# A change to a kernel

A Trainium2 kernel in raw Bass. Each change is traced through the code before it is run; then its result is given, and at the end why.

## The inputs

From the reference program:

~~~python
kernel_name = 'mk_prb_d1_jaxref_r8_616b84'
~~~

The reference program's inputs, by name, type and shape:

~~~text
L0_attn_x: float32 [4, 512, 128]
L0_attn_w_qkv: float32 [384, 128]
L0_attn_w_proj: float32 [128, 128]
L0_attn_b_proj: float32 [128]
L0_attn_rel_bias_table: float32 [32, 16]
L0_ffn_q_nw: float32 [255, 128]
L0_ffn_q_nb: float32 [255]
L0_ffn_q_w1: float32 [256, 128, 16]
L0_ffn_q_b1: float32 [256, 16]
L0_ffn_q_w2: float32 [256, 16, 128]
L0_ffn_q_b2: float32 [256, 128]
L0_ffn_k_nw: float32 [255, 128]
L0_ffn_k_nb: float32 [255]
L0_ffn_k_w1: float32 [256, 128, 16]
L0_ffn_k_b1: float32 [256, 16]
L0_ffn_k_w2: float32 [256, 16, 128]
L0_ffn_k_b2: float32 [256, 128]
L0_ffn_v_nw: float32 [255, 128]
L0_ffn_v_nb: float32 [255]
L0_ffn_v_w1: float32 [256, 128, 16]
L0_ffn_v_b1: float32 [256, 16]
L0_ffn_v_w2: float32 [256, 16, 128]
L0_ffn_v_b2: float32 [256, 128]
L0_ffn_f_nw: float32 [255, 128]
L0_ffn_f_nb: float32 [255]
L0_ffn_f_w1: float32 [256, 128, 16]
L0_ffn_f_b1: float32 [256, 16]
L0_ffn_f_w2: float32 [256, 16, 128]
L0_ffn_f_b2: float32 [256, 128]
~~~

## The kernel

This version passes the check below. Parts that the changes do not touch are left out, as marked.

~~~python
from contextlib import ExitStack
import concourse.bass as bass
from concourse import mybir
F32 = mybir.dt.float32
F32R = mybir.dt.float32r
BF16 = mybir.dt.bfloat16
I32 = mybir.dt.int32
ALU = mybir.AluOpType
ACT = mybir.ActivationFunctionType
X = mybir.AxisListType.X
P = 128
NB, NS = 4, 512
KT = NS // P
NT = NB * KT
H, D = 16, 8
HG = 4
HR = P // HG
NG = H // HG
BUCKETS = 32
SAT = 96
WIN = P + 2 * SAT
STRIP = 2 * NS - P
LEAVES, LW, NODES = 256, 16, 256
LB = P // LW
BLK = LEAVES // LB
TILES = NT + BLK
GT = 4
LOGIT_BANKS = (2, 3, 4, 5, 6, 7, 0, 1)
GROUPS = TILES // GT
GPS = GROUPS // NG
NTREE = 3
TF = 3
ROW = P + 1
WROW = 2 * P + 1
U = HG * KT
LAG = 4
SLOTS = U + LAG
WEIGH_AT = 5
STAGES = [(1, "x0"), (3, "h0"), (5, "m0"), (6, "x1"), (8, "y0"), (9, "h1"), (11, "m1"), (13, "x2"), (15, "y1"),
          (17, "h2"), (18, "m2"), (19, "y2")]
EPS_LN, EPS_SD = 1e-5, 1e-5
LOWEST = -3.0e38
C_ID, C_LQ, C_LK, C_HEAD, C_ONE, C_LEAF, C_B8, C_T, C_REV, C_N = 0, 128, 129, 130, 134, 138, 139, 171, 219, 347
CREDIT = {"ks": 1, "km": 1, "max": 2, "acc": 1, "osb": 1, "pv": 8, "p2": 17, "ot": 1, "pr": 1, "at": 1, "ex": 2,
          "yl": 1, "hr": 1, "hh": 1, "hm": 1, "mk": 1, "yy": 1, "st": 16,
          "f_xs": 2, "f_h": 2, "f_hr": 2, "f_hm": 2, "f_y": 2, "f_yl": 2, "f_st0": 16, "f_st1": 16}
FG = 4
F_PE = "x0 x1 h0 m0 x2 h1 m1 x3 y0 h2 m2 y1 h3 m3 y2 y3".split()
F_DVE = "x0 x1 x2 m0 x3 m1 y0 m2 y1 m3 y2 y3".split()
def window(kt):
    return max(0, P * kt - SAT), min(NS, P * kt + P + SAT)
def stages(tree, g, at):
    return [] if tree is None else [(what[0], GPS * g + int(what[1])) for slot_, what in STAGES if slot_ == at]
def backward(a):
    (step, n), (one, cols) = a.ap
    return bass.AP(tensor=a.tensor, offset=a.offset + one * (cols - 1), ap=[[step, n], [-one, cols]])
def build(nc, x, wq, wk, wv, wp, bp, table, onehot, cf, cb, nw, nb, wl, b2, out):
    bias_hi = nc.dram_tensor("bias_hi", [H, 2 * NS], F32).ap()
    bias_lo = nc.dram_tensor("bias_lo", [H, 2 * NS], F32).ap()
    bias_bf = nc.dram_tensor("bias_bf", [H, 2 * NS], BF16).ap()
    xs = [nc.dram_tensor(f"xs{t}", [TILES * P, ROW], F32).ap() for t in range(2)]
    ys = [nc.dram_tensor(f"ys{t}", [TILES * P, P], F32).ap() for t in range(NTREE)]
    ctx = ExitStack()
    with ctx:
        def sb(name, shape, dt=F32):
            return ctx.enter_context(nc.sbuf_tensor(name, shape, dt))
        xnT = sb("xnT", [P, NB * NS])
        u_hi = sb("u_hi", [P, H, WIN], F32R)
        u_lo = sb("u_lo", [P, H, WIN], F32R)
        strip = sb("strip", [P, H, STRIP], BF16)
        qs = sb("qs", [P, 2, NS], F32R)
        km = sb("km", [P, 2, HG, NS], F32R)
        ks = sb("ks", [P, NS])
        pt = sb("pt", [P, 2, HG, NS])
        osb = sb("osb", [P, NS])
        v_all = sb("v_all", [P, NT, P])
        v_aug = sb("v_aug", [P, 2, KT, HG, HR])
        mx = sb("mx", [P, KT, P])
        att = sb("att", [P, KT, P])
        attT = sb("attT", [P, NS])
        acc = sb("acc", [P, NT, P])
        wq_s = sb("wq_s", [P, NG, P])
        wk_s = sb("wk_s", [P, NG, P])
        wv_s = sb("wv_s", [P, P])
        wp_s = sb("wp_s", [P, P])
        rc = sb("rc", [P, KT, HG])
        far = sb("far", [P, 2, H])
        cst = sb("cst", [P, C_N])
        rev_r = sb("rev_r", [P, P], F32R)
        cbt = sb("cbt", [P, 2, P], BF16)
        xr = sb("xr", [P, NT, ROW])
        yt = sb("yt", [P, NTREE, NT, P])
        xl = sb("xl", [P, 2, GT, ROW])
        wt = sb("wt", [P, 2, GT, WROW])
        xTs = sb("xTs", [P, GT, P])
        hr = sb("hr", [P, GT, P])
        hm = sb("hm", [P, GT, P])
        yl = sb("yl", [P, GT, P])
# ... lines 99 to 101 left out
        st = sb("st", [P, 8, NT])
        whole = sb("whole", [P, NT + BLK], I32)
        sm = sb("sm", [P, 5, TILES])
        flat = lambda a: a.rearrange("p a b -> p (a b)")
        t1, t2, t3 = flat(pt[:, 0]), flat(pt[:, 1]), flat(yt[:, 0])
        xn2T = flat(yt[:, 1])
        end = strip[:].rearrange("p a b -> p (a b)").bitcast(F32)
        tok = lambda a: a.rearrange("p (t c) -> p t c", c=P)
        f_hi = km[0:H, 0, 0:2].rearrange("p a b -> p (a b)")
        f_lo = km[0:H, 0, 2:4].rearrange("p a b -> p (a b)")
        f_bf = attT[0:H, :].bitcast(BF16)
        bpb = att[:, 0, :]
        tab_s = osb[0:BUCKETS, 0:H]
        b_ex, b_pT = (ks[:], flat(mx[:])), (osb[:], attT[:])
        f_wt = end[:, 0:FG * GT * WROW].rearrange("p (q t c) -> p q t c", q=FG, c=WROW)
        f_xl = end[:, FG * GT * WROW:FG * GT * (WROW + ROW)].rearrange("p (q t c) -> p q t c", q=FG, c=ROW)
        f_xTs, f_hr, f_hm, f_yl = (tuple(pt[:, k // 2, k % 2 * 2 + i].rearrange("p (t c) -> p t c", c=P)
                                         for i in range(2)) for k in range(4))
        ps = ctx.enter_context(nc.psum_tensor("ps", [P, 8, NS], F32))
        OB, WB = 4, 6
        BB = {"x": 5, "h": 5, "m": 7, "y": 7}
        PJ = (1, 0)
        bank = lambda i: ps[:, i, :]
        S = {n: ctx.enter_context(nc.semaphore(n)) for n in (
            "d_x d_c d_w d_u d_b d_f d_z d_n d_sc z_mx "
            "sl tick rt_in rt_out ones ln_sub ln_sq ln_out xT_ps xT_sb tab_ps tab_sb v_ps v_sb lg bit oh5 rk rt id wsc "
# ... lines 128 to 131 left out
        LD = [S["ld0"], S["ld1"]]
        FX, FW = ([S[f"{n}{q}"] for q in range(FG)] for n in ("fx", "fw"))
        FST = [S["f_st0"], S["f_st1"]]
        block = ctx.enter_context(nc.Block())
        def f_weights(eng, m, q, tiles):
            for k in tiles:
                e = eng.value_load(ew[0:1, bass.ds(m * GT + (TF * TILES + k), 1)], min_val=0, max_val=4 * BLK - 1)
                eng.dma_start(f_wt[:, q, k, :], wl[bass.ds(e, 1), :, :].rearrange("a p c -> p (a c)")).then_inc(FW[q], 16)
        @block.sync
        def _(sp):
            for n, k in CREDIT.items():
                sp.sem_inc(S[n], k)
            sp.dma_start(acc[:], x.rearrange("b (t p) c -> p (b t) c", p=P)).then_inc(S["d_x"], 16)
            sp.dma_start(cst[:], cf).then_inc(S["d_c"], 16)
            sp.dma_start(cbt[:], cb).then_inc(S["d_c"], 16)
            for i, t in enumerate((xTs, hr)):
                sp.dma_start(flat(t[0:BUCKETS]), onehot[:, i * NS:(i + 1) * NS]).then_inc(S["d_f"], 16)
            sp.dma_start(tab_s, table).then_inc(S["d_f"], 16)
            sp.dma_start(bpb, bass.AP(tensor=bp.tensor, offset=0, ap=[[0, P], [1, P]])).then_inc(S["d_w"], 16)
# ... lines 151 to 170 left out
            for dst, tab in ((u_hi, bias_hi), (u_lo, bias_lo)):
                sp.dma_start(dst[:].bitcast(F32), bass.AP(tensor=tab.tensor, offset=NS - P - SAT,
                                                          ap=[[1, P], [2 * NS, H], [1, WIN]])).then_inc(S["d_u"], 16)
            sp.dma_start(strip[:], bass.AP(tensor=bias_bf.tensor, offset=0,
                                           ap=[[1, P], [2 * NS, H], [1, STRIP]])).then_inc(S["d_u"], 16)
            def load(t, m, par, n):
                for k in range(GT):
                    e = sp.value_load(ew[0:1, bass.ds(n * GT + k, 1)], min_val=0, max_val=4 * BLK - 1)
                    sp.dma_start(wt[:, par, k, :], wl[bass.ds(e, 1), :, :].rearrange("a p c -> p (a c)")).then_inc(LD[par], 16)
                sp.dma_start(xl[:, par], xs[t % 2][bass.ds(m * GT * P, GT * P), :].rearrange("(t p) c -> p t c", p=P)
                             ).then_inc(LD[par], 16)
            def store(t, m, n):
                sp.wait_ge(S["yl"], n + 1 + CREDIT["yl"])
                sp.dma_start(ys[t][bass.ds(m * GT * P, GT * P), :].rearrange("(t p) c -> p t c", p=P), yl[:]
                             ).then_inc(S["st"], 16)
            def tree(t, n0, following):
                with sp.Fori(0, GROUPS // 2 - 1) as i:
                    for par in range(2):
# ... lines 189 to 198 left out
            def f_rows(m, q):
                sp.dma_start(f_xl[:, q], xs[TF % 2][bass.ds(m * GT * P, GT * P), :].rearrange("(t p) c -> p t c", p=P)
                             ).then_inc(FX[q], 16)
# ... lines 202 to 205 left out
            for t in range(NTREE):
                tree(t, t * GROUPS, t + 1 if t + 1 < NTREE else None)
            sp.wait_ge(S["max"], U * NB * NG + CREDIT["max"])
            sp.dma_start(end[:, 0:NODES], nw[:, TF, :]).then_inc(S["d_n"], 16)
            sp.dma_start(end[:, NODES:2 * NODES], bass.AP(tensor=nb.tensor, offset=TF * NODES, ap=[[0, P], [1, NODES]])
# ... lines 211 to 217 left out
            def f_store(m, q):
                sp.wait_ge(S["f_yl"], m + 1 + CREDIT["f_yl"])
                sp.dma_start(ys[0][bass.ds(m * GT * P, GT * P), :].rearrange("(t p) c -> p t c", p=P), f_yl[q % 2]
                             ).then_inc(FST[q % 2], 16)
# ... lines 222 to 231 left out
            for b in range(NB):
                sp.wait_ge(S[f"g_o{b}"], 16 * KT)
                sp.dma_start(out[b].rearrange("(t p) c -> p t c", p=P), acc[:, b * KT:(b + 1) * KT, :]).then_inc(S["d_out"], 16)
            sp.wait_ge(S["d_out"], 16 * NB)
        @block.gpsimd
        def _(pool):
            pool.memset(flat(mx[:]), 0.0).then_inc(S["z_mx"], 1)
            pool.memset(xr[:, :, P:ROW], 0.0).then_inc(S["ones"], 1)
            pool.memset(v_aug[:].rearrange("p a b c d -> p (a b c d)"), 1.0).then_inc(S["ones"], 1)
            def scatter(t):
                pool.wait_ge(S["sl"], t + 1)
                if t >= 2:
                    pool.wait_ge(S["mk"], GROUPS * (t - 1) + CREDIT["mk"])
                for k in range(NT):
                    pool.indirect_dma_start(out=xs[t % 2][:, :], out_offset=bass.IndirectOffsetOnAxis(ap=slot[:, t, k:k + 1], axis=0),
                                            in_=xr[:, k, :], in_offset=None).then_inc(S["d_sc"], 16)
                pool.wait_ge(S["d_sc"], 16 * NT * (t + 1))
            def fetch(dst, src, idx, op, done):
                pool.indirect_dma_start(out=dst, out_offset=None, in_=src[:, :],
                                        in_offset=bass.IndirectOffsetOnAxis(ap=idx, axis=0), compute_op=op).then_inc(done, 16)
            def gather_b2(t):
                for k in range(NT):
                    fetch(yt[:, t, k, :], b2, leaf[:, t, k:k + 1], ALU.bypass, S["g_b"])
            def gather(t):
                pool.wait_ge(S["g_b"], 16 * NT * (t + 1))
                pool.wait_ge(S["st"], 16 * GROUPS * (t + 1) + CREDIT["st"])
                for k in range(NT):
                    fetch(yt[:, t, k, :], ys[t], slot[:, t, k:k + 1], ALU.add, S["g_y"])
                pool.wait_ge(S["g_y"], 16 * NT * (t + 1))
            pool.wait_ge(S["d_z"], 32)
            scatter(0)
            scatter(1)
            pool.wait_ge(S["id"], NTREE)
            gather_b2(0)
            gather_b2(1)
# ... lines 267 to 280 left out
        def _(dve):
            V = nc.vector
            count = [0]
            def then(ins):
                count[0] += 1
                ins.then_inc(S["dv"], 1)
                dve.wait_ge(S["dv"], count[0])
            col = lambda c, n=1: cst[:, c:c + n]
            lg_bank = lambda k: bank(k).rearrange("p (t n) -> p t n", n=NODES)
            def norm(src, dst, k, diff, sq):
                then(V.tensor_reduce(st[:, k, :], src, X, ALU.add))
                then(V.tensor_scalar(st[:, k, :], st[:, k, :], -1.0 / P, None, ALU.mult))
                V.tensor_tensor(diff, src, st[:, k, :].unsqueeze(2).to_broadcast([P, NT, P]), ALU.add).then_inc(S["ln_sub"], 1)
                dve.wait_ge(S["ln_sq"], k // 2 + 1)
                then(V.tensor_reduce(st[:, k + 1, :], sq, X, ALU.add))
            def inverse_root(k, nth):
                v, r, e = st[:, k, :], st[:, 6, :], st[:, 7, :]
                dve.wait_ge(S["rt_in"], nth)
                dve.wait_ge(S["rt_out"], nth)
                then(V.reciprocal(r, st[:, 5, :]))
                then(V.tensor_tensor(e, r, r, ALU.mult))
                then(V.tensor_tensor(e, e, v, ALU.mult))
                then(V.tensor_scalar(e, e, -0.5, 1.5, ALU.mult, ALU.add))
                then(V.tensor_tensor(v, r, e, ALU.mult))
            dve.wait_ge(S["d_x"], 16)
            norm(acc[:], None, 0, tok(t1), tok(t2))
            V.tensor_scalar(st[:, 1, :], st[:, 1, :], 1.0 / P, EPS_LN, ALU.mult, ALU.add).then_inc(S["rt_in"], 1)
            inverse_root(1, 1)
            V.tensor_tensor(tok(t1), tok(t1), st[:, 1, :].unsqueeze(2).to_broadcast([P, NT, P]), ALU.mult).then_inc(S["ln_out"], 1)
            dve.wait_ge(S["ln_out"], 1)
            norm(tok(t1), None, 2, tok(t3), tok(t2))
            V.tensor_scalar(st[:, 3, :], st[:, 3, :], 1.0 / (P - 1), None, ALU.mult).then_inc(S["rt_in"], 1)
            dve.wait_ge(S["rt_out"], 2)
            then(V.tensor_scalar(st[:, 6, :], st[:, 5, :], 1e-18, None, ALU.max))
            then(V.reciprocal(st[:, 6, :], st[:, 6, :]))
            then(V.tensor_tensor(st[:, 6, :], st[:, 6, :], st[:, 3, :], ALU.mult))
            then(V.tensor_tensor(st[:, 6, :], st[:, 6, :], st[:, 5, :], ALU.add))
            V.tensor_scalar(st[:, 3, :], st[:, 6, :], 0.5, EPS_SD, ALU.mult, ALU.add).then_inc(S["rt_in"], 1)
            inverse_root(3, 3)
            V.tensor_tensor(xr[:, :, 0:P], tok(t3), st[:, 3, :].unsqueeze(2).to_broadcast([P, NT, P]), ALU.mult).then_inc(S["ln_out"], 1)
            dve.wait_ge(S["tab_ps"], 1)
            rev = ps[0:H, WB - 1:WB + 1, :]
# ... lines 323 to 329 left out
            V.tensor_copy(rev_r[:], col(C_REV, P)).then_inc(S["wsc"], 1)
            V.tensor_scalar(wq_s[:], wq_s[:], float(D) ** -0.5, None, ALU.mult).then_inc(S["wsc"], 1)
            V.tensor_tensor(acc[:], acc[:], bpb.unsqueeze(1).to_broadcast([P, NT, P]), ALU.add).then_inc(S["wsc"], 1)
            dve.wait_ge(S["ones"], 2)
            def route(t, nbv, bits, work):
# ... lines 335 to 377 left out
                V.tensor_tensor(rows, bank(0).rearrange("p (t n) -> p t n", n=BLK),
                                c(1).unsqueeze(1).to_broadcast([P, NT, BLK]), ALU.add).then_inc(S["rt"], 1)
                dve.wait_ge(S["rt"], t + 1)
                then(V.tensor_tensor(rows, rows, here, ALU.mult))
                then(V.tensor_reduce(st[:, 5, :], rows, X, ALU.add))
                V.tensor_copy(slot[:, t, :], st[:, 5, :])
                if t:
                    dve.wait_ge(S["d_sc"], 16 * NT * t)
                V.tensor_copy(xr[:, :, P], whole[:, 0:NT]).then_inc(S["sl"], 1)
                past = wb[:, 62 * NT:62 * NT + TILES * BLK].rearrange("p (t n) -> p t n", n=BLK)
                then(V.tensor_tensor(past, c(3).unsqueeze(1).to_broadcast([P, TILES, BLK]),
# ... lines 389 to 400 left out
            def split_q(n, par):
                dve.wait_ge(S["h"], 2 * n + 2)
                V.scalar_tensor_tensor(qs[:, par], qs[:, par].bitcast(F32), col(C_LQ), bank(PJ[0]), ALU.mult, ALU.add
                                       ).then_inc(S["qs"], 1)
            def split_k(n, par):
                dve.wait_ge(S["h"], 2 * n + 1)
                dve.wait_ge(S["km"], HG * n + 1)
                V.scalar_tensor_tensor(ks[:], ks[:], col(C_LK), bank(PJ[1]), ALU.mult, ALU.add).then_inc(S["ks"], 1)
                dve.wait_ge(S["ks"], n + 1 + CREDIT["ks"])
                for j in range(HG):
                    V.tensor_scalar(km[:, par, j], ks[:], col(C_HEAD + j), col(C_ONE + j), ALU.mult, ALU.add
                                    ).then_inc(S["km"], 1)
            def row_max(n, g, u):
                qt, j = divmod(u, HG)
                dve.wait_ge(S["p1"], U * n + u + 1)
                dve.sem_inc(S["tick"], 1)
                b0 = P * qt
                V.tensor_tensor_reduce(out=bank(u % 2), in0=bank(u % 2), in1=strip[:, HG * g + j, b0:b0 + NS],
                                       scale=1.0, scalar=LOWEST, op0=ALU.add, op1=ALU.max,
                                       accum_out=mx[:, qt, HR * j + 24:HR * j + 25]).then_inc(S["max"], 1)
            def sub_max(n, par):
                dve.wait_ge(S["mt"], n + 1)
                V.tensor_tensor(qs[:, par], qs[:, par].bitcast(F32), bank(WB), ALU.subtract).then_inc(S["qs2"], 1)
            def normalise(n, b, g):
                dve.wait_ge(S["ot"], n + 1 + CREDIT["ot"])
                if g == 0:
                    dve.wait_ge(S["at"], b + CREDIT["at"])
                o = bank(WB).rearrange("p (t j r) -> p t j r", t=KT, r=HR)
                V.reciprocal(rc[:], o[:, :, :, D]).then_inc(S["rc"], 1)
                dve.wait_ge(S["rc"], n + 1)
                a = att[:, :, g * HG * D:(g + 1) * HG * D].rearrange("p t (j d) -> p t j d", d=D)
                V.tensor_tensor(a, o[:, :, :, 0:D], rc[:].unsqueeze(3).to_broadcast([P, KT, HG, D]), ALU.mult
                                ).then_inc(S["norm"], 1)
            def add_out(b):
                dve.wait_ge(S["pr"], b + 1 + CREDIT["pr"])
                a = acc[:, bass.ds(b * KT, KT), :]
                V.tensor_tensor(a, a, bank(WB).rearrange("p (t c) -> p t c", c=P), ALU.add).then_inc(S["acc"], 1)
            def stage(k, n):
                if k == "m":
                    dve.wait_ge(S["mk"], n + 1 + CREDIT["mk"])
                    dve.wait_ge(S["hr"], n + 1 + CREDIT["hr"])
                    dve.wait_ge(S["yy"], n + CREDIT["yy"])
                    V.scalar_tensor_tensor(flat(hm[:]), bank(BB[k]), col(C_LEAF), flat(hr[:]), ALU.is_equal, ALU.mult
                                           ).then_inc(S["hm"], 1)
                elif k == "y":
                    dve.wait_ge(S["yy"], n + 1 + CREDIT["yy"])
                    dve.wait_ge(S["st"], 16 * n + CREDIT["st"])
                    V.tensor_copy(flat(yl[:]), bank(BB[k])).then_inc(S["yl"], 1)
            def step(b, g, nxt, tree):
                n = b * NG + g
                par = g % 2
                sub_max(n, par)
                if nxt:
                    split_k(n + 1, 1 - par)
                    split_q(n + 1, 1 - par)
                if g > 0:
                    normalise(n - 1, b, g - 1)
                for slot_ in range(SLOTS):
                    if slot_ >= LAG and nxt:
                        row_max(n + 1, nxt[1], slot_ - LAG)
                    for k, i in stages(tree, g, slot_):
                        stage(k, tree * GROUPS + i)
                if g == NG - 1:
                    normalise(n, b, g)
                    add_out(b)
            dve.wait_ge(S["d_u"], 48)
            split_k(0, 0)
            split_q(0, 0)
            dve.wait_ge(S["d_z"], 32)
            for u in range(U):
                row_max(0, 0, u)
            with dve.Fori(0, NTREE) as b:
                for g in range(NG):
                    step(b, g, (b, g + 1) if g + 1 < NG else (b + 1, 0), b)
            for g in range(NG):
                step(NB - 1, g, (NB - 1, g + 1) if g + 1 < NG else None, None)
            for i in range(NT + 3):
                if i < NT:
                    dve.wait_ge(S["s_ps"], i + 1)
                    V.tensor_reduce(st[:, 6, i:i + 1], bank(i % 2), X, ALU.max, negate=True).then_inc(S["s_mx"], 1)
                if i >= 3:
                    r = i - 3
                    dve.wait_ge(S["o_ps"], r + 1)
                    then(V.reciprocal(st[:, 7, r:r + 1], st[:, 5, r:r + 1]))
                    V.scalar_tensor_tensor(xr[:, r, 0:P], ps[:, OB + r % KT, 0:P], st[:, 7, r:r + 1],
                                           xr[:, r, 0:P], ALU.mult, ALU.add).then_inc(S["y_sb"], 1)
            dve.wait_ge(S["y_sb"], NT)
            V.tensor_tensor(acc[:], acc[:], xr[:, :, 0:P], ALU.add).then_inc(S["y_add"], 1)
            dve.wait_ge(S["d_n"], 64)
            nbf = end[:, NODES:2 * NODES]
            then(V.tensor_scalar(nbf, nbf, -1.0, None, ALU.mult))
            bits_f = end[:, 1024:3072].bitcast(BF16).rearrange("p (t n) -> p t n", n=NODES)
            route(TF, nbf, bits_f, end[:, 3072:5120])
            with dve.Fori(0, GROUPS // FG) as i:
                for what in F_DVE:
                    q = int(what[1])
                    m, par = i * FG + q, q % 2
                    if what[0] == "x":
                        dve.wait_ge(S["f_x"], m + 1)
                        dve.wait_ge(S["f_h"], m - 1 + CREDIT["f_h"])
                        V.tensor_copy(flat(f_xTs[par]), bank(par)).then_inc(S["f_xs"], 1)
                    elif what[0] == "m":
                        dve.wait_ge(S["f_m"], m + 1)
# ... lines 504 to 507 left out
                    else:
                        dve.wait_ge(S["f_y"], m + 1 + CREDIT["f_y"])
                        dve.wait_ge(FST[par], i * (16 * FG // 2) + (16 * (q // 2) + CREDIT["f_st0"]))
                        V.tensor_copy(flat(f_yl[par]), bank(6 + par)).then_inc(S["f_yl"], 1)
        @block.scalar
        def _(act):
            A = nc.scalar
            def root(nth, k):
                act.wait_ge(S["rt_in"], nth)
                A.activation(st[:, 5, :], st[:, k, :], ACT.Sqrt).then_inc(S["rt_out"], 1)
            for k, (src, dst) in enumerate(((t1, t2), (t3, t2))):
                act.wait_ge(S["ln_sub"], k + 1)
# ... lines 520 to 525 left out
            for k in range(4):
                act.wait_ge(S["xT_ps"], k + 1)
                A.activation(xnT[:, k * NS:(k + 1) * NS], bank(k), ACT.Copy).then_inc(S["xT_sb"], 1)
            for k in range(4):
                act.wait_ge(S["v_ps"], k + 1)
                A.activation(flat(v_all[:, 4 * k:4 * k + 4, :]), bank(k), ACT.Copy).then_inc(S["v_sb"], 1)
            for k in range(4):
                act.wait_ge(S["xT_ps"], 4 + k + 1)
                A.activation(xn2T[:, k * NS:(k + 1) * NS], bank(4 + k), ACT.Copy).then_inc(S["xT_sb"], 1)
            def high(n, which, par):
                act.wait_ge(S["proj"], 2 * n + 2 - which)
                if which == 0:
                    act.wait_ge(S["p2"], U * n + 1)
                    A.activation(qs[:, par], bank(PJ[0]), ACT.Copy).then_inc(S["h"], 1)
                else:
                    act.wait_ge(S["km"], HG * n + 1)
                    A.activation(ks[:].bitcast(F32R), bank(PJ[1]), ACT.Copy).then_inc(S["h"], 1)
            def values(n, b, g, par):
                act.wait_ge(S["pv"], KT * n + 4)
                A.activation(v_aug[:, par, :, :, 0:D],
                             v_all[:, bass.ds(b * KT, KT), g * HG * D:(g + 1) * HG * D].rearrange("p t (j d) -> p t j d", d=D),
                             ACT.Copy).then_inc(S["vr"], 1)
            def exps(n, g, u):
                kt, j = divmod(u, HG)
                act.wait_ge(S["p2"], U * n + u + 1 + CREDIT["p2"])
                act.wait_ge(S["pv"], KT * n + kt - 1 + CREDIT["pv"])
                lo, hi = window(kt)
                cuts = [(a, b_, c) for a, b_, c in ((0, lo, far[:, 1, HG * g + j:HG * g + j + 1]), (lo, hi, 0.0),
                                                    (hi, NS, far[:, 0, HG * g + j:HG * g + j + 1])) if b_ > a]
                for a, b_, c in cuts:
                    last = A.activation(pt[:, kt % 2, j, a:b_], ps[:, 2 + u % 2, a:b_], ACT.Exp, bias=c)
                last.then_inc(S["ex"], 1)
            def stage(k, n, par):
                if k == "x":
                    act.wait_ge(S["xT"], n + 1)
                    act.wait_ge(S["hh"], n + CREDIT["hh"])
                    A.activation(flat(xTs[:]), bank(BB[k]), ACT.Copy).then_inc(S["xTs"], 1)
                elif k == "h":
                    act.wait_ge(S["hh"], n + 1 + CREDIT["hh"])
                    act.wait_ge(S["hm"], n + CREDIT["hm"])
                    for i in range(GT):
                        last = A.activation(hr[:, i, :], ps[:, BB[k], i * P:(i + 1) * P], ACT.Relu, bias=wt[:, par, i, 2 * P:WROW])
                    last.then_inc(S["hr"], 1)
            def step(b, g, nxt, tree):
                n = b * NG + g
                if nxt:
                    high(n + 1, 1, 1 - g % 2)
                for slot_ in range(SLOTS):
                    if slot_ < U:
                        exps(n, g, slot_)
                    if slot_ == 0 and nxt:
                        high(n + 1, 0, 1 - g % 2)
                    if slot_ == 10 and nxt:
                        values(n + 1, nxt[0], nxt[1], (g + 1) % 2)
                    for k, i in stages(tree, g, slot_):
                        stage(k, tree * GROUPS + i, i % 2)
                act.wait_ge(S["pv"], KT * n + KT + CREDIT["pv"])
                act.wait_ge(S["ot"], n + CREDIT["ot"])
                A.activation(osb[:], bank(OB), ACT.Copy).then_inc(S["osb"], 1)
                if g == NG - 1:
                    act.wait_ge(S["at"], b + 1 + CREDIT["at"])
                    act.wait_ge(S["pr"], b + CREDIT["pr"])
                    A.activation(attT[:], bank(WB), ACT.Copy).then_inc(S["ats"], 1)
            act.wait_ge(S["ones"], 2)
            high(0, 1, 0)
            high(0, 0, 0)
            values(0, 0, 0, 0)
            act.wait_ge(S["d_b"], 48)
            act.wait_ge(S["wsc"], 3)
            with act.Fori(0, NTREE) as b:
                for g in range(NG):
                    step(b, g, (b, g + 1) if g + 1 < NG else (b + 1, 0), b)
            for g in range(NG):
                step(NB - 1, g, (NB - 1, g + 1) if g + 1 < NG else None, None)
            for t in range(8):
                act.wait_ge(S["t_ps"], t + 1)
                A.activation(flat(pt[:, t % 2])[:, t // 2 * NS:(t // 2 + 1) * NS], bank(t % 8), ACT.Copy,
                             scale=float(P) ** -0.5 if t % 2 == 0 else 1.0).then_inc(S["t_sb"], 1)
            for i in range(NT + 1):
                if i < NT:
                    act.wait_ge(S["s_mx"], i + 1)
                    if i >= 2:
                        act.wait_ge(S["pT_ps"], i - 1)
                    A.activation(b_ex[i % 2], bank(i % 2), ACT.Exp, bias=st[:, 6, i:i + 1], accum_out=st[:, 5, i:i + 1]
                                 ).then_inc(S["s_ex"], 1)
                if i >= 1:
                    act.wait_ge(S["pT_ps"], i)
                    if i >= 3:
                        act.wait_ge(S["o_ps"], i - 2)
                    A.activation(b_pT[(i - 1) % 2], bank(2 + (i - 1) % 2), ACT.Copy).then_inc(S["pT_sb"], 1)
            for k in range(4):
                act.wait_ge(S["xT_ps"], 8 + k + 1)
                A.activation(xnT[:, k * NS:(k + 1) * NS], bank(4 + k), ACT.Copy).then_inc(S["xT_sb"], 1)
            def f_hidden(i, q):
                m = i * FG + q
                act.wait_ge(S["f_h"], m + 1 + CREDIT["f_h"])
                act.wait_ge(S["f_hm"], m - 1 + CREDIT["f_hm"])
                for k in range(GT):
                    last = A.activation(f_hr[q % 2][:, k, :], ps[:, 2 + q % 2, k * P:(k + 1) * P], ACT.Gelu,
                                        bias=f_wt[:, q, k, 2 * P:WROW])
                last.then_inc(S["f_hr"], 1)
            def f_next(i, q):
                act.wait_ge(S["f_y"], i * FG + (q + 1 + CREDIT["f_y"]))
                f_weights(act, i * FG + (q + FG), q, range(GT // 2, GT))
# ... lines 630 to 639 left out
        def _(pe):
            T = nc.tensor
# ... lines 642 to 650 left out
            def transposes(src, b0, done):
                for k in range(4):
                    for i in range(4):
                        last = T.transpose(quarter(b0 + k, i), src(4 * k + i), ident)
                    last.then_inc(S[done], 1)
# ... lines 656 to 665 left out
            def logits(src, w, banks=LOGIT_BANKS):
                for k in banks:
                    for i in range(2):
                        last = T.matmul(ps[:, k, i * NODES:(i + 1) * NODES], src[:, (2 * k + i) * P:(2 * k + i + 1) * P], w,
                                        start=True, stop=True)
                    last.then_inc(S["lg"], 1)
            def ranks(t, work):
                wb = work.bitcast(BF16)
                o = wb[:, 30 * NT:62 * NT].rearrange("p (t n) -> p t n", n=BLK)
                tri, ones = cbt[:, 0], cbt[:, 1]
                pe.wait_ge(S["oh5"], t + 1)
                T.matmul(bank(0), tri, wb[:, 30 * NT:62 * NT], start=True, stop=False)
                for i in range(NT - 1):
                    T.matmul(ps[:, 0, (i + 1) * BLK:], ones, o[:, i:i + 1, :].to_broadcast([P, NT - 1 - i, BLK]),
                             start=False, stop=i == NT - 2)
                for i in range(NT):
                    last = T.matmul(ps[:, 1, 0:BLK], ones, o[:, i, :], start=i == 0, stop=i == NT - 1)
                last.then_inc(S["rk"], 1)
# ... lines 684 to 697 left out
            def project(n, b, g, which):
                T.matmul(bank(PJ[which]), (wq_s, wk_s)[which][:, g, :], xnT[:, bass.ds(b * NS, NS)], start=True, stop=True
                         ).then_inc(S["proj"], 1)
            def scores_q(n, u, par):
                qt, j = divmod(u, HG)
                if u == 0:
                    pe.wait_ge(S["qs"], n + 1)
                if u < HG:
                    pe.wait_ge(S["km"], HG * n + j + 1 + CREDIT["km"])
                pe.wait_ge(S["max"], U * n + u - 1 + CREDIT["max"])
                T.matmul(bank(u % 2), qs[:, par, qt * P:(qt + 1) * P], backward(km[:, par, j, :]), start=True, stop=True
                         ).then_inc(S["p1"], 1)
            def scores_k(n, g, u, par):
                kt, j = divmod(u, HG)
                if u == 0:
                    pe.wait_ge(S["qs2"], n + 1)
                pe.wait_ge(S["ex"], U * n + u - 1 + CREDIT["ex"])
                lo, hi = window(kt)
                u0 = lo - P * kt + SAT
                T.matmul(bank(2 + u % 2), km[:, par, j, kt * P:(kt + 1) * P], qs[:, par, :], start=True, stop=False)
                for half, stop in ((u_hi, False), (u_lo, True)):
                    last = T.matmul(ps[:, 2 + u % 2, lo:hi], rev_r[:], half[:, HG * g + j, u0:u0 + hi - lo], start=False, stop=stop)
                last.then_inc(S["p2"], 1)
            def weigh(n, kt, par):
                pe.wait_ge(S["ex"], U * n + HG * kt + HG + CREDIT["ex"])
                if kt == 0:
                    pe.wait_ge(S["vr"], n + 1)
                    pe.wait_ge(S["osb"], n + CREDIT["osb"])
                for j in range(HG):
                    last = T.matmul(ps[HR * j:HR * j + HR, OB, :], v_aug[:, par, kt, j, :], pt[:, kt % 2, j, :],
                                    start=kt == 0, stop=kt == KT - 1)
                last.then_inc(S["pv"], 1)
            def max_rows(n, b, g):
                pe.wait_ge(S["max"], U * n + U + CREDIT["max"])
                if g == 0:
                    pe.wait_ge(S["acc"], b + CREDIT["acc"])
                elif g == 1:
                    pe.wait_ge(S["qs2"], n)
                else:
                    pe.wait_ge(S["norm"], n - 1)
                for k in range(KT):
                    last = T.transpose(quarter(WB, k), mx[:, k, :], ident)
                last.then_inc(S["mt"], 1)
            def tokens_first(n, g_is_last):
                pe.wait_ge(S["osb"], n + 1 + CREDIT["osb"])
                if g_is_last:
                    pe.wait_ge(S["norm"], n)
                else:
                    pe.wait_ge(S["qs2"], n + 2)
                for k in range(KT):
                    last = T.transpose(quarter(WB, k), osb[:, k * P:(k + 1) * P], ident)
                last.then_inc(S["ot"], 1)
            def output(b):
                pe.wait_ge(S["norm"], b * NG + NG)
                for k in range(KT):
                    last = T.transpose(quarter(WB, k), att[:, k, :], ident)
                last.then_inc(S["at"], 1)
                pe.wait_ge(S["ats"], b + 1)
                for k in range(KT):
                    last = T.matmul(quarter(WB, k), attT[:, k * P:(k + 1) * P], wp_s[:], start=True, stop=True)
                last.then_inc(S["pr"], 1)
            def stage(k, n, half, par):
                if k == "x":
                    pe.wait_ge(LD[par], half * (16 * (GT + 1)) + 16 * (GT + 1))
                    pe.wait_ge(S["hr"], n + CREDIT["hr"])
                    for i in range(GT):
                        last = T.transpose(quarter(BB[k], i), xl[:, par, i, 0:P], ident)
                    last.then_inc(S["xT"], 1)
                elif k == "h":
                    pe.wait_ge(S["xTs"], n + 1)
                    for i in range(GT):
                        last = T.matmul(quarter(BB[k], i), wt[:, par, i, 0:P], xTs[:, i, :], start=True, stop=True)
                    last.then_inc(S["hh"], 1)
                elif k == "m":
                    pe.wait_ge(S["yl"], n + CREDIT["yl"])
                    for i in range(GT):
                        last = T.transpose(quarter(BB[k], i), xl[:, par, i, P:ROW].to_broadcast([P, P]), ident)
                    last.then_inc(S["mk"], 1)
                else:
                    pe.wait_ge(S["hm"], n + 1 + CREDIT["hm"])
                    for i in range(GT):
                        last = T.matmul(quarter(BB[k], i), hm[:, i, :], wt[:, par, i, P:2 * P], start=True, stop=True)
                    last.then_inc(S["yy"], 1)
            def step(b, g, nxt, tree):
                n = b * NG + g
                par = g % 2
                max_rows(n, b, g)
                if nxt:
                    project(n + 1, nxt[0], nxt[1], 1)
                for slot_ in range(SLOTS):
                    if slot_ < U:
                        scores_k(n, g, slot_, par)
                    if slot_ == 0 and nxt:
                        project(n + 1, nxt[0], nxt[1], 0)
                    if slot_ == 2 and g > 0:
                        tokens_first(n - 1, False)
                    if slot_ >= LAG and nxt:
                        scores_q(n + 1, slot_ - LAG, 1 - par)
                    if slot_ >= WEIGH_AT and (slot_ - WEIGH_AT) % HG == 0:
                        weigh(n, (slot_ - WEIGH_AT) // HG, par)
                    for k, i in stages(tree, g, slot_):
                        stage(k, tree * GROUPS + i, tree * (GROUPS // 2) + i // 2, i % 2)
                if g == NG - 1:
                    tokens_first(n, True)
                    output(b)
            pe.wait_ge(S["wsc"], 3)
            pe.wait_ge(S["rt"], NTREE)
            project(0, 0, 0, 1)
            project(0, 0, 0, 0)
            for u in range(U):
                scores_q(0, u, 0)
            pe.wait_ge(S["d_u"], 48)
            with pe.Fori(0, NTREE) as b:
                for g in range(NG):
                    step(b, g, (b, g + 1) if g + 1 < NG else (b + 1, 0), b)
            for g in range(NG):
                step(NB - 1, g, (NB - 1, g + 1) if g + 1 < NG else None, None)
            pe.wait_ge(S["acc"], NB + CREDIT["acc"])
            pe.wait_ge(S["g_y"], 16 * NT * 3)
            pe.wait_ge(S["yl"], NTREE * GROUPS + CREDIT["yl"])
            for t in range(8):
                for i in range(KT):
                    last = T.transpose(quarter(t, i), yt[:, t % 2, t // 2 * KT + i, :], ident)
                last.then_inc(S["t_ps"], 1)
            pe.wait_ge(S["t_sb"], 8)
            qT, kT = flat(pt[:, 0]), flat(pt[:, 1])
            def b_scores(i):
                if i >= 2:
                    pe.wait_ge(S["s_ex"], i - 1)
                T.matmul(bank(i % 2), qT[:, i * P:(i + 1) * P], kT[:, i // KT * NS:(i // KT + 1) * NS], start=True, stop=True
                         ).then_inc(S["s_ps"], 1)
            def b_weigh(i):
                pe.wait_ge(S["pT_sb"], i + 1)
                if i >= KT:
                    pe.wait_ge(S["y_sb"], i - KT + 1)
                for k in range(KT):
                    last = T.matmul(quarter(OB + i % KT, 0), b_pT[i % 2][:, k * P:(k + 1) * P], yt[:, 2, i // KT * KT + k, :],
                                    start=k == 0, stop=k == KT - 1)
                last.then_inc(S["o_ps"], 1)
            b_scores(0)
            b_scores(1)
            for i in range(NT):
                pe.wait_ge(S["s_ex"], i + 1)
                if i >= 2:
                    pe.wait_ge(S["pT_sb"], i - 1)
                for k in range(KT):
                    last = T.transpose(quarter(2 + i % 2, k), b_ex[i % 2][:, k * P:(k + 1) * P], ident)
                last.then_inc(S["pT_ps"], 1)
                if i + 2 < NT:
                    b_scores(i + 2)
                if i >= 1:
                    b_weigh(i - 1)
            b_weigh(NT - 1)
            pe.wait_ge(S["y_sb"], NT)
            transposes(lambda i: xr[:, i, 0:P], 4, "xT_ps")
            pe.wait_ge(S["xT_sb"], 12)
            pe.wait_ge(S["d_n"], 64)
            logits(xnT, end[:, 0:NODES])
            ranks(TF, end[:, 3072:5120])
            pe.wait_ge(S["rt"], TF + 1)
            with pe.Fori(0, GROUPS // FG) as i:
                for what in F_PE:
                    q = int(what[1])
                    m, par = i * FG + q, q % 2
                    if what[0] == "x":
# ... lines 863 to 885 left out
def bucket_of(distance):
    import numpy as np
    edges = np.array([1, 2, 3, 4, 5, 6, 7, 8, 12, 16, 23, 32, 46, 64, 91])
    return (distance > 0) * (BUCKETS // 2) + np.searchsorted(edges, np.abs(distance), side="right")
# ... lines 890 to 907 left out
def kernel(**inp):
# ... lines 909 to 915 left out
    def spread(w_part, parts):
        o = np.zeros((P, NG, HG, HR), np.float32)
        v = w_part.T.reshape(P, NG, HG, D)
        for k in range(parts):
            o[:, :, :, k * D:(k + 1) * D] = v
        return o.reshape(P, NG, P)
# ... lines 922 to 941 left out
    args = [nc.dram_tensor(f"in_{k}", v.shape, mybir.dt.from_np(v.dtype), kind="ExternalInput").ap() for k, v in arrays.items()]
    out = nc.dram_tensor("out", (NB, NS, P), F32, kind="ExternalOutput").ap()
# ... lines 944 to 947 left out
~~~

## The check

Each version is built for the chip and then run in the instruction-level simulator with its race detector on. The run must end, and the outputs must be finite and agree with the reference within bounds. A version can fail by a data race, a semaphore race, a deadlock, NaN or inf, wrong values, a read of memory that it has not written, or a refusal by the build. The simulator fills memory that was never written with NaN and refuses most reads of bytes that still belong to an earlier tile.

## Change 1, to the kernel above

~~~diff
--- before.py
+++ after.py
@@ -47,6 +47,13 @@
 FG = 4
 F_PE = "x0 x1 h0 m0 x2 h1 m1 x3 y0 h2 m2 y1 h3 m3 y2 y3".split()
 F_DVE = "x0 x1 x2 m0 x3 m1 y0 m2 y1 m3 y2 y3".split()
+QK_AT = (1, 3, 5, 7, 9, 11, 13, 15)
+ATT_TILES = (0, 5, 5, 6)
+ATT_PE, ATT_DVE, ATT_ACT = {"s": 0, "p": 2, "o": 3}, {"s": 0, "o": 4}, {"s": 1, "p": 2}
+def attend(delays, tree, g, at):
+    if tree is not None:
+        return []
+    return [(k, sum(ATT_TILES[:g]) + r) for r in range(ATT_TILES[g]) for k, d in delays.items() if 3 * r + d == at]
 def window(kt):
     return max(0, P * kt - SAT), min(NS, P * kt + P + SAT)
 def stages(tree, g, at):
@@ -75,6 +82,7 @@
         osb = sb("osb", [P, NS])
         v_all = sb("v_all", [P, NT, P])
         v_aug = sb("v_aug", [P, 2, KT, HG, HR])
+        b_pT = sb("b_pT", [P, NS])
         mx = sb("mx", [P, KT, P])
         att = sb("att", [P, KT, P])
         attT = sb("attT", [P, NS])
@@ -112,7 +120,9 @@
         f_bf = attT[0:H, :].bitcast(BF16)
         bpb = att[:, 0, :]
         tab_s = osb[0:BUCKETS, 0:H]
-        b_ex, b_pT = (ks[:], flat(mx[:])), (osb[:], attT[:])
+        qT = [flat(t[:]) for t in (xTs, hr, hm, yl)]
+        kT = wt[:].rearrange("p a b c -> p (a b c)")
+        b_ex = [xl[:].rearrange("p a b c -> p (a b c)")[:, i * NS:(i + 1) * NS] for i in range(2)]
         f_wt = end[:, 0:FG * GT * WROW].rearrange("p (q t c) -> p q t c", q=FG, c=WROW)
         f_xl = end[:, FG * GT * WROW:FG * GT * (WROW + ROW)].rearrange("p (q t c) -> p q t c", q=FG, c=ROW)
         f_xTs, f_hr, f_hm, f_yl = (tuple(pt[:, k // 2, k % 2 * 2 + i].rearrange("p (t c) -> p t c", c=P)
@@ -446,6 +456,15 @@
                     dve.wait_ge(S["yy"], n + 1 + CREDIT["yy"])
                     dve.wait_ge(S["st"], 16 * n + CREDIT["st"])
                     V.tensor_copy(flat(yl[:]), bank(BB[k])).then_inc(S["yl"], 1)
+            def attention(k, i):
+                if k == "s":
+                    dve.wait_ge(S["s_ps"], i + 1)
+                    V.tensor_reduce(st[:, 6, i:i + 1], bank(BB["x"]), X, ALU.max, negate=True).then_inc(S["s_mx"], 1)
+                else:
+                    dve.wait_ge(S["o_ps"], i + 1)
+                    then(V.reciprocal(st[:, 7, i:i + 1], st[:, 5, i:i + 1]))
+                    V.scalar_tensor_tensor(xr[:, i, 0:P], ps[:, BB["m"], 0:P], st[:, 7, i:i + 1], xr[:, i, 0:P],
+                                           ALU.mult, ALU.add).then_inc(S["y_sb"], 1)
             def step(b, g, nxt, tree):
                 n = b * NG + g
                 par = g % 2
@@ -460,6 +479,8 @@
                         row_max(n + 1, nxt[1], slot_ - LAG)
                     for k, i in stages(tree, g, slot_):
                         stage(k, tree * GROUPS + i)
+                    for k, i in attend(ATT_DVE, tree, g, slot_):
+                        attention(k, i)
                 if g == NG - 1:
                     normalise(n, b, g)
                     add_out(b)
@@ -474,16 +495,7 @@
                     step(b, g, (b, g + 1) if g + 1 < NG else (b + 1, 0), b)
             for g in range(NG):
                 step(NB - 1, g, (NB - 1, g + 1) if g + 1 < NG else None, None)
-            for i in range(NT + 3):
-                if i < NT:
-                    dve.wait_ge(S["s_ps"], i + 1)
-                    V.tensor_reduce(st[:, 6, i:i + 1], bank(i % 2), X, ALU.max, negate=True).then_inc(S["s_mx"], 1)
-                if i >= 3:
-                    r = i - 3
-                    dve.wait_ge(S["o_ps"], r + 1)
-                    then(V.reciprocal(st[:, 7, r:r + 1], st[:, 5, r:r + 1]))
-                    V.scalar_tensor_tensor(xr[:, r, 0:P], ps[:, OB + r % KT, 0:P], st[:, 7, r:r + 1],
-                                           xr[:, r, 0:P], ALU.mult, ALU.add).then_inc(S["y_sb"], 1)
+            dve.wait_ge(S["acc"], NB + CREDIT["acc"])
             dve.wait_ge(S["y_sb"], NT)
             V.tensor_tensor(acc[:], acc[:], xr[:, :, 0:P], ALU.add).then_inc(S["y_add"], 1)
             dve.wait_ge(S["d_n"], 64)
@@ -566,6 +578,25 @@
                     for i in range(GT):
                         last = A.activation(hr[:, i, :], ps[:, BB[k], i * P:(i + 1) * P], ACT.Relu, bias=wt[:, par, i, 2 * P:WROW])
                     last.then_inc(S["hr"], 1)
+            def qk_out(t):
+                act.wait_ge(S["t_ps"], t + 1)
+                if t == 0:
+                    act.wait_ge(S["st"], 16 * NTREE * GROUPS + CREDIT["st"])
+                b_ = t // 2
+                A.activation(kT[:, b_ * NS:(b_ + 1) * NS] if t % 2 else qT[b_], bank(BB["xm"[t % 2]]), ACT.Copy,
+                             scale=1.0 if t % 2 else float(P) ** -0.5).then_inc(S["t_sb"], 1)
+            def attention(k, i):
+                if k == "s":
+                    act.wait_ge(S["s_mx"], i + 1)
+                    if i >= 2:
+                        act.wait_ge(S["pT_ps"], i - 1)
+                    A.activation(b_ex[i % 2], bank(BB["x"]), ACT.Exp, bias=st[:, 6, i:i + 1], accum_out=st[:, 5, i:i + 1]
+                                 ).then_inc(S["s_ex"], 1)
+                else:
+                    act.wait_ge(S["pT_ps"], i + 1)
+                    if i >= 1:
+                        act.wait_ge(S["o_ps"], i)
+                    A.activation(b_pT[:], bank(BB["m"]), ACT.Copy).then_inc(S["pT_sb"], 1)
             def step(b, g, nxt, tree):
                 n = b * NG + g
                 if nxt:
@@ -579,6 +610,10 @@
                         values(n + 1, nxt[0], nxt[1], (g + 1) % 2)
                     for k, i in stages(tree, g, slot_):
                         stage(k, tree * GROUPS + i, i % 2)
+                    for k, i in attend(ATT_ACT, tree, g, slot_):
+                        attention(k, i)
+                    if tree is None and g == 0 and slot_ in QK_AT:
+                        qk_out(QK_AT.index(slot_))
                 act.wait_ge(S["pv"], KT * n + KT + CREDIT["pv"])
                 act.wait_ge(S["ot"], n + CREDIT["ot"])
                 A.activation(osb[:], bank(OB), ACT.Copy).then_inc(S["osb"], 1)
@@ -597,22 +632,6 @@
                     step(b, g, (b, g + 1) if g + 1 < NG else (b + 1, 0), b)
             for g in range(NG):
                 step(NB - 1, g, (NB - 1, g + 1) if g + 1 < NG else None, None)
-            for t in range(8):
-                act.wait_ge(S["t_ps"], t + 1)
-                A.activation(flat(pt[:, t % 2])[:, t // 2 * NS:(t // 2 + 1) * NS], bank(t % 8), ACT.Copy,
-                             scale=float(P) ** -0.5 if t % 2 == 0 else 1.0).then_inc(S["t_sb"], 1)
-            for i in range(NT + 1):
-                if i < NT:
-                    act.wait_ge(S["s_mx"], i + 1)
-                    if i >= 2:
-                        act.wait_ge(S["pT_ps"], i - 1)
-                    A.activation(b_ex[i % 2], bank(i % 2), ACT.Exp, bias=st[:, 6, i:i + 1], accum_out=st[:, 5, i:i + 1]
-                                 ).then_inc(S["s_ex"], 1)
-                if i >= 1:
-                    act.wait_ge(S["pT_ps"], i)
-                    if i >= 3:
-                        act.wait_ge(S["o_ps"], i - 2)
-                    A.activation(b_pT[(i - 1) % 2], bank(2 + (i - 1) % 2), ACT.Copy).then_inc(S["pT_sb"], 1)
             for k in range(4):
                 act.wait_ge(S["xT_ps"], 8 + k + 1)
                 A.activation(xnT[:, k * NS:(k + 1) * NS], bank(4 + k), ACT.Copy).then_inc(S["xT_sb"], 1)
@@ -778,6 +797,40 @@
                     for i in range(GT):
                         last = T.matmul(quarter(BB[k], i), hm[:, i, :], wt[:, par, i, P:2 * P], start=True, stop=True)
                     last.then_inc(S["yy"], 1)
+            def qk_in(t):
+                if t == 0:
+                    pe.wait_ge(S["hr"], NTREE * GROUPS + CREDIT["hr"])
+                    pe.wait_ge(S["yl"], NTREE * GROUPS + CREDIT["yl"])
+                    pe.wait_ge(S["g_y"], 16 * NT * 2)
+                if t >= 2:
+                    pe.wait_ge(S["t_sb"], t - 1)
+                for i in range(KT):
+                    last = T.transpose(quarter(BB["xm"[t % 2]], i), yt[:, t % 2, t // 2 * KT + i, :], ident)
+                last.then_inc(S["t_ps"], 1)
+            def attention(k, i):
+                b_, c = divmod(i, KT)
+                if k == "s":
+                    if i == 0:
+                        pe.wait_ge(S["t_sb"], 2 * NB)
+                    else:
+                        pe.wait_ge(S["s_ex"], i)
+                    T.matmul(bank(BB["x"]), qT[b_][:, c * P:(c + 1) * P], kT[:, b_ * NS:(b_ + 1) * NS], start=True, stop=True
+                             ).then_inc(S["s_ps"], 1)
+                elif k == "p":
+                    pe.wait_ge(S["s_ex"], i + 1)
+                    if i >= 1:
+                        pe.wait_ge(S["y_sb"], i)
+                    for k_ in range(KT):
+                        last = T.transpose(quarter(BB["m"], k_), b_ex[i % 2][:, k_ * P:(k_ + 1) * P], ident)
+                    last.then_inc(S["pT_ps"], 1)
+                else:
+                    pe.wait_ge(S["pT_sb"], i + 1)
+                    if i == 0:
+                        pe.wait_ge(S["g_y"], 16 * NT * 3)
+                    for k_ in range(KT):
+                        last = T.matmul(quarter(BB["m"], 0), b_pT[:, k_ * P:(k_ + 1) * P], yt[:, 2, b_ * KT + k_, :],
+                                        start=k_ == 0, stop=k_ == KT - 1)
+                    last.then_inc(S["o_ps"], 1)
             def step(b, g, nxt, tree):
                 n = b * NG + g
                 par = g % 2
@@ -797,6 +850,10 @@
                         weigh(n, (slot_ - WEIGH_AT) // HG, par)
                     for k, i in stages(tree, g, slot_):
                         stage(k, tree * GROUPS + i, tree * (GROUPS // 2) + i // 2, i % 2)
+                    for k, i in reversed(attend(ATT_PE, tree, g, slot_)):
+                        attention(k, i)
+                    if tree is None and g == 0 and slot_ in QK_AT:
+                        qk_in(QK_AT.index(slot_))
                 if g == NG - 1:
                     tokens_first(n, True)
                     output(b)
@@ -813,41 +870,6 @@
             for g in range(NG):
                 step(NB - 1, g, (NB - 1, g + 1) if g + 1 < NG else None, None)
             pe.wait_ge(S["acc"], NB + CREDIT["acc"])
-            pe.wait_ge(S["g_y"], 16 * NT * 3)
-            pe.wait_ge(S["yl"], NTREE * GROUPS + CREDIT["yl"])
-            for t in range(8):
-                for i in range(KT):
-                    last = T.transpose(quarter(t, i), yt[:, t % 2, t // 2 * KT + i, :], ident)
-                last.then_inc(S["t_ps"], 1)
-            pe.wait_ge(S["t_sb"], 8)
-            qT, kT = flat(pt[:, 0]), flat(pt[:, 1])
-            def b_scores(i):
-                if i >= 2:
-                    pe.wait_ge(S["s_ex"], i - 1)
-                T.matmul(bank(i % 2), qT[:, i * P:(i + 1) * P], kT[:, i // KT * NS:(i // KT + 1) * NS], start=True, stop=True
-                         ).then_inc(S["s_ps"], 1)
-            def b_weigh(i):
-                pe.wait_ge(S["pT_sb"], i + 1)
-                if i >= KT:
-                    pe.wait_ge(S["y_sb"], i - KT + 1)
-                for k in range(KT):
-                    last = T.matmul(quarter(OB + i % KT, 0), b_pT[i % 2][:, k * P:(k + 1) * P], yt[:, 2, i // KT * KT + k, :],
-                                    start=k == 0, stop=k == KT - 1)
-                last.then_inc(S["o_ps"], 1)
-            b_scores(0)
-            b_scores(1)
-            for i in range(NT):
-                pe.wait_ge(S["s_ex"], i + 1)
-                if i >= 2:
-                    pe.wait_ge(S["pT_sb"], i - 1)
-                for k in range(KT):
-                    last = T.transpose(quarter(2 + i % 2, k), b_ex[i % 2][:, k * P:(k + 1) * P], ident)
-                last.then_inc(S["pT_ps"], 1)
-                if i + 2 < NT:
-                    b_scores(i + 2)
-                if i >= 1:
-                    b_weigh(i - 1)
-            b_weigh(NT - 1)
             pe.wait_ge(S["y_sb"], NT)
             transposes(lambda i: xr[:, i, 0:P], 4, "xT_ps")
             pe.wait_ge(S["xT_sb"], 12)
~~~

### Trace

**Step 1. Inventory.**
- Constants: `QK_AT`, `ATT_TILES` (0,5,5,6), delay tables, `attend`.
- Allocation: new `b_pT` [128,512] F32.
- Aliases: `qT` = xTs/hr/hm/yl, `kT` = `wt`, `b_ex` = halves of `xl`. Formerly these were pt, ks, mx, osb and attT.
- DVE: `attention` on banks 5 and 7, `st` rows 5/6/7, `xr`; hooked into `step`. The tail loop goes and a wait on `acc` comes.
- ACT: `qk_out`, `attention`; the tail loops go.
- PE: `qk_in`, `attention`; the tail goes with its waits on `g_y` 768, `yl` and `t_sb`.

**Step 2. Space and shapes.** Bytes per partition in the printed tensors before the change:
- xnT 8192, u_hi and u_lo 40960, strip 28672, qs 4096, km 16384, ks 2048, pt 16384, osb 2048: 118784.
- v_all 8192, v_aug 4096, mx/att/attT 6144, acc 8192, weights 5120, rc and far 192, cst 1388, rev_r and cbt 1024: 153132.
- xr 8256, yt 24576, xl 4128, wt 8224, four stage buffers 8192, st 512, whole 192, sm 960: 208172.

With `b_pT` this is 210220. The Trainium skill's SBUF page gives about 208 KiB usable, which leaves about 2,600. Three allocation lines are left out. The visible uses of `slot`, `leaf` and `ew` suggest 256 + 256 + 768 bytes. That fits, with a small residual risk.

Views: `wt` has 2·4·257 = 2056 columns and `kT` needs 2048. `xl` has 1032 and `b_ex` needs 1024. Each `qT` entry has 512.

**Step 3. Timetable.** `attend` returns [] unless `tree is None`, so only the static last batch (b=3) has attention. Tiles are 0–4 in g=1, 5–9 in g=2, 10–15 in g=3. The largest slot is 3·5+4 = 19, below `SLOTS` = 20, so none of the 16 tiles is dropped. Tree stages return [] in that batch, so banks 5 and 7 have no other user: scores use 0–3, `OB` is 4, `WB` is 6.

**Step 4. Are banks 5 and 7 free at `qk_in(0)`?** GROUPS = 12. PE waits `hr` ≥ 37 and `yl` ≥ 37, counting the credit of 1. The first closes ACT's last read of bank 5, the second DVE's last read of bank 7. For t=2, `t_sb` ≥ 1 frees bank 5; for t=7, `t_sb` ≥ 6 covers t=5, the previous user of bank 7.

**Step 5. Are yt[0] and yt[1] complete?** PE waits `g_y` ≥ 512. Each `gather` waits for its own 256·(t+1) before the next, so increments of the third cannot fill the count early. yt[2] is first read by o0, behind `pe.wait_ge(S["g_y"], 16 * NT * 3)`.

**Step 6. Are the reused buffers free?**
- xTs (t=0): its reader is the PE "h" matmul, followed by `hh`, then `hr`, on which PE waited before `t_ps`.
- hr (t=2) and hm (t=4): their readers are DVE "m" and PE "y", both upstream of `yl` 37.
- yl (t=6): its reader is the store DMA. ACT waits `st` ≥ 16·36+16 = 592 at t=0, the full total, so no partial completion can satisfy it.
- wt (t=1): readers are PE, and ACT's bias, closed by `hr`. Its loads were waited for through `LD` before the final "x" stages. xl has only PE readers, earlier in PE order and before `s_ps`.

Whether SP prefetches past tree 2 lies in left-out `tree` lines; the call passes `following` None.

**Step 7. Bank 5 during attention.** s0 waits `t_sb` 8. For tile i, DVE reduces after `s_ps` i+1; ACT exponentiates after `s_mx` i+1; PE overwrites for i+1 after `s_ex` i+1. The engines therefore take turns. `b_ex[i%2]` is rewritten after `pT_ps` ≥ i-1, which is transpose i-2. For i=15 that is 14, covering tile 13.

**Step 8. Bank 7 and b_pT.** p_i waits `s_ex` i+1 and `y_sb` i, so o_{i-1} has been consumed. ACT copies after `pT_ps` i+1 and after `o_ps` i, so the single `b_pT` is no longer read. o_i waits `pT_sb` i+1 before it overwrites quarter 0 with `start=True`. Its four matmuls form one group and nothing is interleaved in the bank. DVE reads after `o_ps`.

**Step 9. Does the new program order deadlock?** g=1: DVE runs `normalise(n-1)` before slot 0 and needs `ot` from PE slot 2. PE reaches slot 2 with `scores_k(2)` needing only exps(0); `tokens_first` precedes p0. DVE then does s0, ACT s0 in slot 1 gets `s_mx`, and PE p0 gets `s_ex`. ACT slot 2 has p2 already and copies p0.

PE slot 3 runs `reversed`, so s1 comes before o0; s1 needs `s_ex` 1. DVE slot 4 does row_max 0 first, fed by PE slot 4, then o0. PE slot 5 p1 needs `s_ex` 2 (ACT slot 4, from DVE slot 3) and `y_sb` 1 (DVE slot 4). No edge points forward.

Middle: PE slot 8 p2 needs ACT slot 7 and DVE slot 7; ACT slot 7 needs PE slot 7.

Last, g=3: s15 is PE slot 15, ACT exp slot 16, p15 slot 17, o15 slot 18, DVE slot 19. Only afterwards come osb, normalise and add_out.

g=0: PE t=2 in slot 5 needs ACT slot 1.

**Step 10. st, xr and `then`.** Could the xr write overtake scatter(2)'s read? o0 is behind `g_y` 768, which follows the scatter that fed tree 2, so it cannot. `st[:,5,i]` from ACT reaches DVE through `s_ex`, PE and `o_ps`. `then` counts in Python, and its new calls lie only in the unrolled batch, so its values stay exact.

**Step 11. Removed waits.** DVE's final add now waits `acc` and `y_sb` 16. PE's transposes into banks 4–7: bank 4 by `osb`, bank 5 by p15's `s_ex` 16, bank 6 by `acc`, bank 7 by `y_sb`. Logits' banks 2 and 3 are covered by weigh's `ex`, banks 0 and 1 by `max_rows`. pt's last old reader is weigh, upstream of `f_x`.

**Step 12. Legality and values.** All PSUM accesses are by PE, ACT or DVE in F32; each DVE op has one PSUM tensor input. Scale, batch index i//4 and yt rows match the removed loops.

**Step 13. Forecast.** No fault emerges. The riskiest new access is ACT writing yl and wt as qT/kT while stores or matmuls might still read them. It is closed by `act.wait_ge(S["st"], 16 * NTREE * GROUPS + CREDIT["st"])` and PE's waits on `hr` and `yl`. The remaining doubts are the left-out allocations and SP lines. A pass is expected.

Verdict before the run: it passes the check (chance of passing: 88 in 100).

### Result

The version passed the check.

## Why change 1 passed

A near version failed with a data race:

~~~text
RaceCondition: Single-core race (core 0)
READ(acc) without proper synchronization with prior op WRITE(acc) which is DVE instruction #946, but this READ is only synchronized with DVE instructions through #945.
Prior Instruction I-3552 : DVE TensorTensor wait:S[pr]>=5 out=[dt.float32@acc_set+1536:[[2048, 128], [1, 512]]] in=[dt.float32@acc_set+1536:[[2048, 128], [1, 512]], dt.float32@ps_set+3072:[[4096, 128], [1, 512]]] op=AluOpType.add  update:S[acc]++1
[cut]
~~~

From that version to this one:

~~~diff
--- before.py
+++ after.py
@@ -496,4 +496,5 @@
             for g in range(NG):
                 step(NB - 1, g, (NB - 1, g + 1) if g + 1 < NG else None, None)
+            dve.wait_ge(S["acc"], NB + CREDIT["acc"])
             dve.wait_ge(S["y_sb"], NT)
             V.tensor_tensor(acc[:], acc[:], xr[:, :, 0:P], ALU.add).then_inc(S["y_add"], 1)
~~~

The place most easily broken is the final add `V.tensor_tensor(acc[:], acc[:], xr[:, :, 0:P], ALU.add)`.

In the old kernel `y_sb` protected it indirectly. PE passed `pe.wait_ge(S["acc"], NB + CREDIT["acc"])` before the attention tail, so every `o_ps`, and the `y_sb` behind it, followed `add_out(3)`. The change moves attention into `step`. Tile 15's `y_sb` now comes in slot 19 of g=3, before `normalise` and `add_out`, so `y_sb` ≥ 16 says nothing about that write.

The near version has only that wait. Its message names the writer, I-3552: `acc_set+1536`, which is b=3, waiting `S[pr]>=5` (3+1+1) and updating `S[acc]++1`. The `acc` read was ordered only through #945, one short of #946. It does not print the reader; the differing line marks it as the final add.

This version adds `dve.wait_ge(S["acc"], NB + CREDIT["acc"])`, value 5: one credit and four `add_out` increments.

The deciding rule follows from the message and the differing line together: an earlier DVE write still needs synchronisation before a later DVE instruction reads what it wrote. The Trainium skill's VectorE page agrees that the DRAIN does not make a same-engine read-after-write safe. The near version on a chip: not run.

The trace in hindsight. The forecast was right. Step 11 decided it, but only recorded "DVE's final add now waits `acc` and `y_sb` 16"; it never showed that `y_sb` had lost its order behind `add_out(3)`, and step 13 ranked another access riskiest.

Step 12 is false at "each DVE op has one PSUM tensor input": the new `V.reciprocal` reads `st[:, 5, i:i + 1]` in SBUF and has none.

Step 6 leaves `wt` "closed by `hr`"; PE's "y" matmul also reads `wt`, and `yl` ≥ 37 closes that.

Step 2's 256 + 256 + 768 bytes were a guess, and step 6's prefetch doubt rests on left-out lines. The pass settles both for this build and simulator run.

To carry over. When work that feeds a semaphore moves ahead of another write on the same engine, check every later wait on that semaphore for order it used to carry indirectly, including a read of what that same engine wrote.
